# Reordering of the steady-state schedule across tensor, scalar, vector and gpsimd queues in a hand-synchronised gated delta-rule kernel

A Trainium2 kernel in raw Bass, reviewed for correctness before it was run.

## The reference

~~~python
import numpy as np
import jax
import jax.numpy as jnp
def _softmax(x, axis=-1):
    return jax.nn.softmax(x, axis=axis)
def _gelu(x):
    return jax.nn.gelu(x, approximate=True)
def _silu(x):
    return jax.nn.silu(x)
def _sigmoid(x):
    return jax.nn.sigmoid(x)
def _layernorm(x, axis=-1, eps=1e-05):
    m = jnp.mean(x, axis=axis, keepdims=True)
    v = jnp.var(x, axis=axis, keepdims=True)
    return (x - m) / jnp.sqrt(v + eps)
def _scatter_add(tgt, idx, src, axis=0):
    return tgt.at[idx].add(src)
def _segment_sum(src, seg, n):
    return jax.ops.segment_sum(src, seg, n)
kernel_name = 'mk_seq_postln_d1_jaxref_r8_1211c7'
def setup_inputs(seed: int=0):
    np.random.seed(seed)
    _w = jnp.asarray
    def _L0_attn_setup():
        import jax, jax.numpy as jnp
        import numpy as np
        from jax import lax
        HID = 256
        NVH = 32
        NKH = 16
        DK = 128
        DV = 128
        KCONV = 4
        EPS = 1e-06
        KEY_DIM = NKH * DK
        VAL_DIM = NVH * DV
        CONV_DIM = 2 * KEY_DIM + VAL_DIM
        B, S = (2, 256)
        def _l2norm(x, eps=1e-06):
            return x * lax.rsqrt(jnp.sum(x * x, axis=-1, keepdims=True) + eps)
        def _causal_depthwise_conv(x, w):
            out = lax.conv_general_dilated(x, w[:, None, :], window_strides=(1,), padding=[(KCONV - 1, 0)], dimension_numbers=('NCH', 'OIH', 'NCH'), feature_group_count=CONV_DIM)
            return out
        def _delta_rule(query, key, value, g, beta):
            q = _l2norm(query.astype(jnp.float32)) * (1.0 / np.sqrt(DK))
            k = _l2norm(key.astype(jnp.float32))
            v = value.astype(jnp.float32)
            qs = jnp.moveaxis(q, 1, 0)
            ks_ = jnp.moveaxis(k, 1, 0)
            vs = jnp.moveaxis(v, 1, 0)
            gs = jnp.moveaxis(g.astype(jnp.float32), 1, 0)
            bs = jnp.moveaxis(beta.astype(jnp.float32), 1, 0)
            state0 = jnp.zeros((q.shape[0], q.shape[2], DK, DV), jnp.float32)
            def step(state, inp):
                q_t, k_t, v_t, g_t, b_t = inp
                state = state * jnp.exp(g_t)[..., None, None]
                kv_mem = jnp.einsum('bhkv,bhk->bhv', state, k_t)
                delta = (v_t - kv_mem) * b_t[..., None]
                state = state + k_t[..., None] * delta[..., None, :]
                out = jnp.einsum('bhkv,bhk->bhv', state, q_t)
                return (state, out)
            _, outs = lax.scan(step, state0, (qs, ks_, vs, gs, bs))
            return jnp.moveaxis(outs, 0, 1)
        key = jax.random.key(seed)
        ks = jax.random.split(key, 10)
        sc = lambda fan_in: 1.0 / np.sqrt(fan_in)
        return {'hidden_states': jax.random.normal(ks[0], (B, S, HID), jnp.float32), 'Wqkv': jax.random.normal(ks[1], (CONV_DIM, HID), jnp.float32) * sc(HID), 'Wz': jax.random.normal(ks[2], (VAL_DIM, HID), jnp.float32) * sc(HID), 'Wb': jax.random.normal(ks[3], (NVH, HID), jnp.float32) * sc(HID), 'Wa': jax.random.normal(ks[4], (NVH, HID), jnp.float32) * sc(HID), 'conv_w': jax.random.normal(ks[5], (CONV_DIM, KCONV), jnp.float32) * sc(KCONV), 'dt_bias': jnp.ones((NVH,), jnp.float32), 'A_log': jnp.log(jax.random.uniform(ks[6], (NVH,), jnp.float32, 0.001, 16.0)), 'norm_w': jnp.ones((DV,), jnp.float32), 'Wout': jax.random.normal(ks[7], (HID, VAL_DIM), jnp.float32) * sc(VAL_DIM)}
    _L0_attn_in = _L0_attn_setup()
    def _L0_ffn_setup():
        import jax, jax.numpy as jnp
        import numpy as np
        key = jax.random.key(seed)
        k1, k2, k3, k4 = jax.random.split(key, 4)
        B, S, D_IN, D_OUT = (4, 512, 256, 256)
        x = jax.random.normal(k1, (B, S, D_IN), dtype=jnp.float32)
        weight = jax.random.normal(k2, (D_OUT, D_IN), dtype=jnp.float32) * 0.02
        scale_weight = jax.random.uniform(k3, (D_OUT,), dtype=jnp.float32, minval=0.5, maxval=1.5)
        bias = jax.random.normal(k4, (D_OUT,), dtype=jnp.float32) * 0.02
        return {'x': x, 'weight': weight, 'scale_weight': scale_weight, 'bias': bias}
    _L0_ffn_in = _L0_ffn_setup()
    _d = {'L0_attn_hidden_states': _L0_attn_in['hidden_states'], 'L0_attn_Wqkv': _L0_attn_in['Wqkv'], 'L0_attn_Wz': _L0_attn_in['Wz'], 'L0_attn_Wb': _L0_attn_in['Wb'], 'L0_attn_Wa': _L0_attn_in['Wa'], 'L0_attn_conv_w': _L0_attn_in['conv_w'], 'L0_attn_dt_bias': _L0_attn_in['dt_bias'], 'L0_attn_A_log': _L0_attn_in['A_log'], 'L0_attn_norm_w': _L0_attn_in['norm_w'], 'L0_attn_Wout': _L0_attn_in['Wout'], 'L0_ffn_weight': _L0_ffn_in['weight'], 'L0_ffn_scale_weight': _L0_ffn_in['scale_weight'], 'L0_ffn_bias': _L0_ffn_in['bias']}
    _x0 = _d['L0_attn_hidden_states']
    _d['L0_attn_hidden_states'] = jax.random.normal(jax.random.fold_in(jax.random.key(seed), 1), (2, 1024, 256), dtype=_x0.dtype)
    del _x0
    return _d
def reference(L0_attn_hidden_states, L0_attn_Wqkv, L0_attn_Wz, L0_attn_Wb, L0_attn_Wa, L0_attn_conv_w, L0_attn_dt_bias, L0_attn_A_log, L0_attn_norm_w, L0_attn_Wout, L0_ffn_weight, L0_ffn_scale_weight, L0_ffn_bias):
    def _L0_attn_ref(hidden_states, Wqkv, Wz, Wb, Wa, conv_w, dt_bias, A_log, norm_w, Wout):
        import jax, jax.numpy as jnp
        import numpy as np
        from jax import lax
        HID = 256
        NVH = 32
        NKH = 16
        DK = 128
        DV = 128
        KCONV = 4
        EPS = 1e-06
        KEY_DIM = NKH * DK
        VAL_DIM = NVH * DV
        CONV_DIM = 2 * KEY_DIM + VAL_DIM
        B, S = (2, 256)
        def _l2norm(x, eps=1e-06):
            return x * lax.rsqrt(jnp.sum(x * x, axis=-1, keepdims=True) + eps)
        def _causal_depthwise_conv(x, w):
            out = lax.conv_general_dilated(x, w[:, None, :], window_strides=(1,), padding=[(KCONV - 1, 0)], dimension_numbers=('NCH', 'OIH', 'NCH'), feature_group_count=CONV_DIM)
            return out
        def _delta_rule(query, key, value, g, beta):
            q = _l2norm(query.astype(jnp.float32)) * (1.0 / np.sqrt(DK))
            k = _l2norm(key.astype(jnp.float32))
            v = value.astype(jnp.float32)
            qs = jnp.moveaxis(q, 1, 0)
            ks_ = jnp.moveaxis(k, 1, 0)
            vs = jnp.moveaxis(v, 1, 0)
            gs = jnp.moveaxis(g.astype(jnp.float32), 1, 0)
            bs = jnp.moveaxis(beta.astype(jnp.float32), 1, 0)
            state0 = jnp.zeros((q.shape[0], q.shape[2], DK, DV), jnp.float32)
            def step(state, inp):
                q_t, k_t, v_t, g_t, b_t = inp
                state = state * jnp.exp(g_t)[..., None, None]
                kv_mem = jnp.einsum('bhkv,bhk->bhv', state, k_t)
                delta = (v_t - kv_mem) * b_t[..., None]
                state = state + k_t[..., None] * delta[..., None, :]
                out = jnp.einsum('bhkv,bhk->bhv', state, q_t)
                return (state, out)
            _, outs = lax.scan(step, state0, (qs, ks_, vs, gs, bs))
            return jnp.moveaxis(outs, 0, 1)
        bsz, seq_len, _ = hidden_states.shape
        mixed_qkv = jnp.einsum('bsh,ch->bcs', hidden_states, Wqkv)
        z = jnp.einsum('bsh,vh->bsv', hidden_states, Wz).reshape(bsz, seq_len, NVH, DV)
        b = jnp.einsum('bsh,nh->bsn', hidden_states, Wb)
        a = jnp.einsum('bsh,nh->bsn', hidden_states, Wa)
        mixed_qkv = jax.nn.silu(_causal_depthwise_conv(mixed_qkv, conv_w)[:, :, :seq_len])
        mixed_qkv = jnp.swapaxes(mixed_qkv, 1, 2)
        query, key_, value = jnp.split(mixed_qkv, [KEY_DIM, 2 * KEY_DIM], axis=-1)
        query = query.reshape(bsz, seq_len, NKH, DK)
        key_ = key_.reshape(bsz, seq_len, NKH, DK)
        value = value.reshape(bsz, seq_len, NVH, DV)
        beta = jax.nn.sigmoid(b)
        g = -jnp.exp(A_log.astype(jnp.float32)) * jax.nn.softplus(a.astype(jnp.float32) + dt_bias)
        rep = NVH // NKH
        query = jnp.repeat(query, rep, axis=2)
        key_ = jnp.repeat(key_, rep, axis=2)
        core = _delta_rule(query, key_, value, g, beta)
        var = jnp.mean(core * core, axis=-1, keepdims=True)
        core_n = core * lax.rsqrt(var + EPS) * norm_w
        core_n = core_n * jax.nn.silu(z.astype(jnp.float32))
        core_n = core_n.reshape(bsz, seq_len, VAL_DIM)
        return jnp.einsum('bsv,hv->bsh', core_n, Wout)
    def _L0_ffn_ref(x, weight, scale_weight, bias):
        import jax, jax.numpy as jnp
        import numpy as np
        w = weight * scale_weight[:, None]
        out = jnp.einsum('bsi,oi->bso', x, w) + bias
        return out
    x = L0_attn_hidden_states
    x = _layernorm(x + _L0_attn_ref(x, L0_attn_Wqkv, L0_attn_Wz, L0_attn_Wb, L0_attn_Wa, L0_attn_conv_w, L0_attn_dt_bias, L0_attn_A_log, L0_attn_norm_w, L0_attn_Wout), axis=-1)
    x = _layernorm(x + _L0_ffn_ref(x, L0_ffn_weight, L0_ffn_scale_weight, L0_ffn_bias), axis=-1)
    return x
_drawn_inputs = setup_inputs
def setup_inputs(seed=0):
    import zlib
    import numpy as np
    out = dict(_drawn_inputs(seed))
    spreads = {'L0_attn_dt_bias': (1.0, 0.6), 'L0_attn_norm_w': (1.0, 0.2)}
    factors = {'L0_ffn_bias': 3.28}
    for name, (base, spread) in spreads.items():
        noise = np.random.default_rng([zlib.crc32(name.encode()), seed]).standard_normal(out[name].shape)
        drawn = base * np.exp(spread * noise) if base else spread * noise
        out[name] = jnp.asarray(drawn.astype(out[name].dtype))
    for name, factor in factors.items():
        out[name] = (out[name] * factor).astype(out[name].dtype)
    return out
~~~

## The kernel before

This version passed the check below.

Parts that the change does not touch are left out, as marked.

~~~python
from contextlib import ExitStack
import numpy as np
import concourse.bass as bass
from concourse import mybir
from concourse.alu_op_type import AluOpType as ALU
F32 = mybir.dt.float32
ACT = mybir.ActivationFunctionType
P = 128
HID = 256
KT = HID // P
NB = 2
NV = 2
U = NB * NV
KH = 16
NVH = KH * NV
SEQ = 1024
NC = SEQ // P
ITEMS = KH * NC
AHEAD = 3
TAPS = 4
WIN = P + TAPS - 1
NX = NC + AHEAD
RING = 4
BLK = 16
NBLK = P // BLK
LANES = NBLK * U
TILES = 6
WCOLS = TILES * KT * P
WSLOT = WCOLS + 4 * TAPS
NSC = 5
L2_EPS = 1e-6
RMS_EPS = 1e-6
LN_EPS = 1e-5
C_ID, C_LE, C_GT, C_ONE, C_OFF, C_LOW, C_END = (
    0, P, 2 * P, 3 * P, 4 * P, 5 * P, 5 * P + BLK * BLK)
def build(nc, xwin, xtok, wall, wab, dtb, alog, normw, wout, fw, fscale, fbias, const, out):
    ctx = ExitStack()
    with ctx:
        def sb(name, shape, dt=F32):
            return ctx.enter_context(nc.sbuf_tensor(name, shape, dt))
        def sem(name):
            return ctx.enter_context(nc.semaphore(name))
# ... lines 43 to 53 left out
        zs = sb("zs", [P, RING, U, P])
        vt = sb("vt", [P, RING, U, P])
        kd = sb("kd", [P, RING, U, P])
        mp = sb("mp", [P, RING, U, 2, P])
        si = sb("si", [P, RING, NSC, U])
        tq = sb("tq", [P, RING, 4])
        moff = sb("moff", [P, 2, U, P])
        tu = sb("tu", [P, 2, 2, U, P])
# ... lines 62 to 68 left out
        ckq = sb("ckq", [P, NB, 2, P])
        cv = sb("cv", [P, NB, NV, P])
        vch = sb("vch", [P, NB, NV, P])
        gle = sb("gle", [P, U, P])
# ... lines 73 to 77 left out
        wk = sb("wk", [P, U])
        nk = sb("nk", [P, NB])
        half = sb("half", [P, U])
        mhalf = sb("mhalf", [P, U])
        n1, n1t, n2 = (sb(n, [P, U, P]) for n in ("n1", "n1t", "n2"))
        v1, v2 = sb("v1", [P, U, P]), sb("v2", [P, U, P])
        lanes = sb("lanes", [LANES, BLK, BLK])
        tl = sb("tl", [LANES, 2, BLK, BLK])
        step_ = BLK * P + BLK
        m_flat = nc.dram_tensor("m_rows", (U * NBLK * step_,), F32).ap()
# ... lines 88 to 90 left out
        from_lanes = nc.dram_tensor("from_lanes", (NBLK, 2, U, BLK, BLK), F32).ap()
# ... lines 92 to 96 left out
        eq = sb("eq", [P, NB])
        sso, var, rstd = sb("sso", [P, U]), sb("var", [P, U]), sb("rstd", [P, U])
        ps = [ctx.enter_context(nc.psum_tensor(f"bank{i}", [P, 512], F32)) for i in range(8)]
        def bank(g, a=None, b=None):
# ... lines 101 to 105 left out
        in_acc, lanes_in, lanes_via, blocks_out, blocks_via, outs = (
            sem(n) for n in "in_acc lanes_in lanes_via blocks_out blocks_via outs".split())
        (p_k, p_q, p_v0, p_v1, p_z, p_ks, p_qs, p_n, p_nt, p_n2, p_v1m, p_v2m, p_v3m, p_v4m, p_y, p_py,
         p_up, p_qkt, p_vt, p_d, p_kk, p_ot, p_wo) = (sem("pe_" + n) for n in (
            "k q v0 v1 z ks qs n nt n2 inv1 inv2 inv3 inv4 y py up qkt vt d kk ot wo").split())
        a_tap, a_thz, a_thkq, a_thv, a_n, a_nt, a_n2, a_o1, a_y, a_ss, a_sso, a_dec = (
            sem("act_" + n) for n in "tap thz thkq thv n nt n2 o1 y ss sso dec".split())
        (d_cvk, d_cvq, d_cv0, d_cv1, d_kq, d_v, d_z, d_dl, d_nt, d_v1, d_v2, d_v3, d_u, d_o, d_s, d_tq, d_rec, d_bp,
         d_wk, d_kd, d_vt, d_mp, d_var, d_on, d_og, d_acc, d_eq, d_si) = (sem("dve_" + n) for n in (
            "cvk cvq cv0 cv1 kq v z dl nt v1 v2 v3 u o s tq rec bp wk kd vt mp var on og acc eq si").split())
        d_tap = [sem(f"dve_tap_{n}") for n in ("k", "q", "v0", "v1")]
        g_le, g_off, g_pm, g_blk, g_nk, g_rstd, g_step = (
            sem("pool_" + n) for n in "le off p blk nk rstd step".split())
        pre, pre_a, pre_d, pre_p = sem("pre"), sem("pre_act"), sem("pre_dve"), sem("pre_pe")
        def wait(eng, s, value):
            if isinstance(value, int) and value <= 0:
                return
            eng.wait_ge(s, value)
        def bc(ap, at, n):
            v = ap.unsqueeze(at)
            shape = list(v.shape)
# ... lines 127 to 151 left out
        def _(sp):
# ... lines 153 to 170 left out
            def body(t, r, cx, loop):
                steady = not isinstance(t, int)
                mb, rb, rt = t + 2, (r + 2) % RING, (r + 1) % 2
                if not steady:
                    counts = count_at(t)
                (mt_m, lanes_m, solved_m, placed_m, lanes_via_m, via_m, read_m) = registers if steady else counts
                back = steady or mb > 0
                if steady or mb >= 0:
                    wait(sp, d_mp, mt_m)
                    wait(sp, lanes_in, lanes_m)
                    sp.dma_start(m_rows, mp[:, rb, :, 0, :]).then_inc(lanes_via, 16)
                if back:
                    wait(sp, g_blk, solved_m)
                    wait(sp, blocks_out, placed_m)
                    for h in range(2):
                        sp.dma_start(from_lanes[:, h].rearrange("p u a b -> u p (a b)"),
                                     tl[:, h].rearrange("l a b -> l (a b)")).then_inc(blocks_via, 16)
                if steady or mb >= 0:
                    sp.wait_ge(lanes_via, lanes_via_m)
                    sp.dma_start(lanes[:], m_diagonal).then_inc(lanes_in, 16)
                if back:
                    sp.wait_ge(blocks_via, via_m)
                    wait(sp, d_acc, read_m)
                    for p in range(NBLK):
                        sp.dma_start(tu[BLK * p:BLK * (p + 1), rt, :, :, BLK * p:BLK * (p + 1)],
                                     from_lanes[p].rearrange("h u a b -> a (h u) b")).then_inc(blocks_out, 16)
                if steady:
                    for c, up in zip(registers, count_step):
                        sp.reg_add(c, c, up)
# ... lines 200 to 211 left out
        def _(pe):
# ... lines 213 to 225 left out
            def body(t, r, cx, loop):
                steady = not isinstance(t, int)
                m1, m2, m3 = t + AHEAD, t + 1, t
                r1, r3 = (r + AHEAD) % RING, r
                e2 = (r + 1) % 2
                do2, do3 = steady or t + 1 >= 0, steady
                w = wh[:, 0:WCOLS].rearrange("p (n k c) -> p n k c", n=TILES, k=KT)
                def units(g, done, left, right):
                    for u in range(U):
                        last = nc.tensor.matmul(bank(g, U, P)[:, u], left(u), right(u), start=True, stop=True)
                    last.then_inc(done, 1)
                def project(g, n, done):
                    for k in range(KT):
                        last = nc.tensor.matmul(bank(g, NB, WIN), w[:, n, k, :], xw[:, cx, k, :, :],
                                                start=k == 0, stop=k == KT - 1)
                    last.then_inc(done, 1)
                def times_state(g, n, done):
                    for b in range(NB):
                        last = nc.tensor.matmul(bank(g, NB, 2 * P)[:, b], kq[:, r3, b, n, :],
                                                state[:, b].rearrange("p v d -> p (v d)"), start=True, stop=True)
                    last.then_inc(done, 1)
                if not steady:
                    wait(pe, a_dec, m1)
                if do3:
                    pe.wait_ge(a_nt, m3 + 1)
                    units(0, p_v1m, lambda u: n1[:, u], lambda u: tu[:, r3 % 2, 1, u])
                if steady and r == 1:
                    pe.wait_ge(in_w, loop[0] * 16 + loop[1] * 16 + 16)
                elif not steady and t == -AHEAD:
                    pe.wait_ge(in_w, 16)
                    pe.wait_ge(pre_a, 7)
                    pe.wait_ge(pre, 1)
                wait(pe, d_vt, m1)
                project(2, 0, p_k)
                wait(pe, d_mp, 4 * m1)
                project(4, 1, p_q)
                if do3:
                    pe.wait_ge(d_kd, m1)
                    pe.wait_ge(a_n2, m3 + 1)
                    pe.wait_ge(d_v1, m3 + 1)
                    units(1, p_v2m, lambda u: n2[:, u], lambda u: v1[:, u])
                    pe.wait_ge(d_on, m3 + 1)
                    times_state(5, 0, p_ks)
                    to_channels(m3)
                    pe.wait_ge(a_dec, m1)
                    pe.wait_ge(d_v2, m3 + 1)
                    units(3, p_v3m, lambda u: n2[:, u], lambda u: v2[:, u])
                    times_state(7, 1, p_qs)
                wait(pe, d_v2, m3 + 1)
                project(9, 2, p_v0)
                if do3:
                    pe.wait_ge(d_acc, m3 + 1)
                    pe.wait_ge(d_v3, m3 + 1)
                    units(6, p_v4m, lambda u: n2[:, u], lambda u: v2[:, u])
                pe.wait_ge(d_cvk, m1 + 1)
                project(10, 3, p_v1)
                pe.wait_ge(d_cvq, m1 + 1)
                zb = bank(12, U, P).rearrange("p (b v) i -> p v b i", b=NB)
                for v in range(NV):
                    for k in range(KT):
                        last = nc.tensor.matmul(zb[:, v], w[:, 4 + v, k, :], xw[:, cx, k, :, TAPS - 1:WIN],
                                                start=k == 0, stop=k == KT - 1)
                last.then_inc(p_z, 1)
                if do3:
                    pe.wait_ge(d_dl, 4 * (m3 + 1))
                    pe.wait_ge(d_u, m3 + 1)
                    units(11, p_y, lambda u: ufin[:, u], lambda u: dl[:, u])
                if do2:
                    pe.wait_ge(blocks_out, 16 * NBLK * (m2 + 1))
                    pe.wait_ge(g_off, m2 + 1)
                    units(13, p_n, lambda u: moff[:, e2, u], lambda u: tu[:, e2, 0, u])
                if do3:
                    pe.wait_ge(a_y, m3 + 1)
                    pe.wait_ge(g_pm, m3 + 1)
                    units(14, p_py, lambda u: mp[:, r3, u, 1, :], lambda u: ys[:, u])
                    pe.wait_ge(a_o1, 4 * (m3 + 1))
                    units(15, p_up, lambda u: kd[:, r3, u], lambda u: ys[:, u])
                if do2:
                    wait(pe, d_og, m3 + 1)
                    pe.wait_ge(a_n, m2 + 1)
                    for u in range(U):
                        last = nc.tensor.transpose(bank(16, U, P)[:, u], n1[:, u], ident)
                    last.then_inc(p_nt, 1)
                pe.wait_ge(d_cv0, m1 + 1)
                pe.wait_ge(d_kq, m1 + 1)
                for n in range(2 * NB):
                    last = nc.tensor.transpose(bank(17, 4, P)[:, n], kq[:, r1, n % NB, n // NB, :], ident)
                last.then_inc(p_qkt, 1)
                pe.wait_ge(d_v, m1 + 1)
                for u in range(U):
                    last = nc.tensor.transpose(bank(18, U, P)[:, u], vch[:, u // NV, u % NV, :], ident)
                last.then_inc(p_vt, 1)
                pe.wait_ge(g_le, m1 + 1)
                nc.tensor.matmul(bank(19), gt, gle[:].rearrange("p u i -> p (u i)"), start=True, stop=True).then_inc(p_d, 1)
                pe.wait_ge(d_z, m1 + 1)
                for b in range(NB):
                    last = nc.tensor.matmul(bank(20, NB, 2 * P)[:, b], kq[:, r1, b, 0, :],
                                            kq[:, r1, b].rearrange("p n i -> p (n i)"), start=True, stop=True)
                last.then_inc(p_kk, 1)
                if do2:
                    pe.wait_ge(a_n, m2 + 1)
                    pe.wait_ge(a_nt, m2 + 1)
                    units(21, p_n2, lambda u: n1t[:, u], lambda u: n1[:, u])
                if do3:
                    pe.wait_ge(d_o, m3 + 1)
                    out_project(m3, loop[0] + (1 if r else loop[1]))
            def to_channels(m):
                pe.wait_ge(d_on, m + 1)
                for u in range(U):
                    last = nc.tensor.transpose(bank(8, U, P)[:, u], os_[:, u], ident)
# ... lines 336 to 354 left out
            def rows_to_channels(c):
                pe.wait_ge(f_y, c + 1)
                wait(pe, f_tc, c - 1)
                for b in range(NB):
                    for k in range(KT):
# ... lines 360 to 363 left out
            for c in range(NC):
# ... lines 365 to 367 left out
                pe.wait_ge(f_wc, 1)
                wait(pe, f_h, c - 1)
                for b in range(NB):
                    for k in range(KT):
# ... lines 372 to 375 left out
        def _(act):
            act.wait_ge(pre_d, 3)
            nc.scalar.activation(ea, ta, ACT.Exp, scale=-1.0).then_inc(pre_a, 1)
            act.wait_ge(pre_a, 1)
            nc.scalar.activation(la, ea, ACT.Ln, bias=1.0).then_inc(pre_a, 1)
            nc.scalar.activation(eb, tb, ACT.Exp, scale=-1.0).then_inc(pre_a, 1)
            nc.scalar.activation(nega, rows[:, NVH:2 * NVH], ACT.Exp).then_inc(pre_a, 1)
            act.wait_ge(pre_p, 2)
            for n in range(3):
                nc.scalar.activation(sc[:, 0:ITEMS, 2 + n, :], ps[2 + n][:].rearrange("p (m u) -> p m u", u=U),
                                     ACT.Exp).then_inc(pre_a, 1)
            def body(t, r, cx, loop):
                steady = not isinstance(t, int)
                m1, m2, m3 = t + AHEAD, t + 1, t
                r1, r3 = (r + AHEAD) % RING, r
                do2, do3 = steady or t + 1 >= 0, steady
                taps = wh[:, WCOLS:WSLOT]
                def tap0(n, dst, g, s, before):
                    act.wait_ge(s, m1 + 1)
                    wait(act, before, m1)
                    nc.scalar.activation(dst, bank(g, NB, WIN)[:, :, 0:P], ACT.Copy,
                                         scale=taps[:, TAPS * n:TAPS * n + 1]).then_inc(a_tap, 1)
                def copy(dst, g, s, done, m, scale=1.0):
                    act.wait_ge(s, m + 1)
                    nc.scalar.activation(dst[:], bank(g, U, P), ACT.Copy, scale=scale).then_inc(done, 1)
                tap0(0, ckq[:, :, 0, :], 2, p_k, d_kq)
                tap0(1, ckq[:, :, 1, :], 4, p_q, d_kq)
                tap0(2, cv[:, :, 0, :], 9, p_v0, d_v)
                if do3:
                    act.wait_ge(p_ot, m3 + 1)
                    for u in range(U):
                        nc.scalar.activation(os_[:, u], bank(7, U, P)[:, u], ACT.Copy,
                                             scale=si[:, r3, 2, u:u + 1]).then_inc(a_o1, 1)
                tap0(3, cv[:, :, 1, :], 10, p_v1, d_v)
                act.wait_ge(d_cvk, m1 + 1)
                act.wait_ge(d_cvq, m1 + 1)
                nc.scalar.activation(kq[:, r1], ckq[:], ACT.Tanh, scale=0.5).then_inc(a_thkq, 1)
                if do3:
                    act.wait_ge(d_og, m3 + 1)
                act.wait_ge(p_z, m1 + 1)
                nc.scalar.activation(zs[:, r1], bank(12, U, P), ACT.Tanh, scale=0.5).then_inc(a_thz, 1)
                if do3:
                    copy(ys, 11, p_y, a_y, m3, -1.0)
                act.wait_ge(d_cv0, m1 + 1)
                act.wait_ge(d_cv1, m1 + 1)
                nc.scalar.activation(vch[:], cv[:], ACT.Tanh, scale=0.5).then_inc(a_thv, 1)
                if steady and r == 0:
                    with act.If(loop[1] > 0):
                        act.dma_start(wh[:], wall[loop[0] + 1]).then_inc(in_w, 16)
                if do2:
                    copy(n1, 13, p_n, a_n, m2)
                if do3:
                    act.wait_ge(d_o, m3 + 1)
                    for u in range(U):
                        nc.scalar.activation(junk[:, 4 + u], os_[:, u], ACT.Square,
                                             accum_out=sso[:, u:u + 1]).then_inc(a_sso, 1)
                if do2:
                    copy(n1t, 16, p_nt, a_nt, m2)
                act.wait_ge(p_qkt, m1 + 1)
                wait(act, d_tq, m1)
                for n in range(2 * NB):
                    nc.scalar.activation(junk[:, n], bank(17, 4, P)[:, n], ACT.Square,
                                         accum_out=ss[:, n:n + 1]).then_inc(a_ss, 1)
                act.wait_ge(p_d, m1 + 1)
                wait(act, d_mp, 4 * m1)
                nc.scalar.activation(dec[:], bank(19, U, P), ACT.Exp).then_inc(a_dec, 1)
                if do2:
                    copy(n2, 21, p_n2, a_n2, m2)
            slots(act, body)
            act.wait_ge(f_wt, 1)
            nc.scalar.activation(wfi[:].rearrange("p k o -> p (k o)"), bank(4), ACT.Copy).then_inc(f_wc, 1)
            for c in range(NC):
                act.wait_ge(f_t, c + 1)
                wait(act, f_o, c - 1)
                nc.scalar.activation(yt[c % 2], bank(c % 2, 4, P), ACT.Copy).then_inc(f_tc, 1)
        @block.vector
        def _(dve):
            nc.vector.memset(state[:], 0.0)
            nc.vector.memset(zs[:, RING - 1], 0.0).then_inc(d_acc, 1)
            nc.vector.memset(os_[:], 0.0).then_inc(d_on, 1)
            nc.vector.memset(tu[:], 0.0)
            nc.vector.memset(half[:], 0.5)
            nc.vector.memset(mhalf[:], -0.5)
            nc.vector.memset(sc[:, ITEMS:], 0.0).then_inc(pre, 1)
            dve.wait_ge(in_c, 16 * 5)
            dve.wait_ge(pre_p, 1)
            n_pre = [0]
            def step(ins):
                n_pre[0] += 1
                ins.then_inc(pre_d, 1)
            for h in range(2):
                ab = ps[h][:].rearrange("p (m n) -> p m n", m=8)
                nc.vector.tensor_tensor(tt[:, 8 * h:8 * h + 8], ab[:, :, NVH:2 * NVH], bc(rows[:, 0:NVH], 1, 8), ALU.add)
                last = nc.vector.tensor_copy(tb[:, 8 * h:8 * h + 8], ab[:, :, 0:NVH])
            step(last)
            dve.wait_ge(pre_d, 1)
            step(nc.vector.tensor_scalar(ta, tt, -1.0, None, ALU.mult))
            dve.wait_ge(pre_d, 2)
            step(nc.vector.tensor_tensor(ta, ta, tt, ALU.max))
            dve.wait_ge(pre_a, 4)
            step(nc.vector.tensor_scalar(eb, eb, 1.0, None, ALU.add))
            dve.wait_ge(pre_d, 4)
            step(nc.vector.reciprocal(eb, eb[:]))
            step(nc.vector.tensor_scalar(tt, tt, 0.0, None, ALU.max))
            dve.wait_ge(pre_d, 6)
            step(nc.vector.tensor_tensor(tt, tt, la, ALU.add))
            dve.wait_ge(pre_d, 7)
            dve.wait_ge(pre_a, 4)
            step(nc.vector.scalar_tensor_tensor(tt, tt, -1.0, bc(nega, 1, NC * NB), ALU.mult, ALU.mult))
            dve.wait_ge(pre_d, 8)
            for b in range(NB):
# ... lines 487 to 496 left out
            def body(t, r, cx, loop):
                steady = not isinstance(t, int)
                m1, m2, m3 = t + AHEAD, t + 1, t
                r1, r3 = (r + AHEAD) % RING, r
                e2 = (r + 1) % 2
                do2, do3 = steady or t + 1 >= 0, steady
                taps = wh[:, WCOLS:WSLOT]
                tiles = ((ckq[:, :, 0, :], 2, d_cvk), (ckq[:, :, 1, :], 4, d_cvq),
                         (cv[:, :, 0, :], 9, d_cv0), (cv[:, :, 1, :], 10, d_cv1))
                def conv(*steps):
                    for n, i in steps:
                        dst, g, done = tiles[n]
                        if i == 1:
                            dve.wait_ge(a_tap, 4 * m1 + n + 1)
                        else:
                            dve.wait_ge(d_tap[n], 2 * m1 + i - 1)
                        nc.vector.scalar_tensor_tensor(
                            dst, bank(g, NB, WIN)[:, :, i:i + P], taps[:, TAPS * n + i:TAPS * n + i + 1], dst,
                            ALU.mult, ALU.add).then_inc(d_tap[n] if i < TAPS - 1 else done, 1)
                def silu2(dst, x, tanh_done, done):
                    dve.wait_ge(tanh_done, m1 + 1)
                    nc.vector.scalar_tensor_tensor(dst, dst, 1.0, x, ALU.add, ALU.mult).then_inc(done, 1)
                flat = lambda ap: ap.rearrange("p a b i -> p (a b i)")
                if not steady and t == -AHEAD:
                    dve.wait_ge(pre, 1)
                    dve.wait_ge(pre_d, 16)
                nc.vector.tensor_scalar(si[:, r1], sc[:, m1], 1.0, None, ALU.mult).then_inc(d_si, 1)
                if do3:
                    dve.wait_ge(p_v1m, m3 + 1)
                    nc.vector.tensor_tensor(v1[:], tu[:, r3 % 2, 1], bank(0, U, P), ALU.subtract).then_inc(d_v1, 1)
                conv((0, 1), (0, 2))
                if do3:
                    dve.wait_ge(p_v2m, m3 + 1)
                    dve.wait_ge(d_v1, m3 + 1)
                    nc.vector.tensor_tensor(v2[:], v1[:], bank(1, U, P), ALU.add).then_inc(d_v2, 1)
                conv((0, 3), (1, 1), (1, 2), (1, 3))
                if do3:
                    dve.wait_ge(p_v3m, m3 + 1)
                    nc.vector.tensor_tensor(v2[:], v1[:], bank(3, U, P), ALU.add).then_inc(d_v3, 1)
                    dve.wait_ge(p_ks, m3 + 1)
                    for u in range(U):
                        nc.vector.scalar_tensor_tensor(dl[:, u], bank(5, U, P)[:, u], si[:, r3, 2, u:u + 1],
                                                       vt[:, r3, u], ALU.mult, ALU.subtract).then_inc(d_dl, 1)
                    gate(m3, (r + RING - 1) % RING)
                    dve.wait_ge(p_v4m, m3 + 1)
                    nc.vector.tensor_tensor(ufin[:], v1[:], bank(6, U, P), ALU.add).then_inc(d_u, 1)
                conv((2, 1), (2, 2), (3, 1), (2, 3), (3, 2), (3, 3))
                silu2(flat(kq[:, r1]), flat(ckq[:]), a_thkq, d_kq)
                silu2(zs[:, r1], bank(12, U, P), a_thz, d_z)
                wait(dve, p_vt, m1)
                silu2(flat(vch[:]), flat(cv[:]), a_thv, d_v)
                if do3:
                    dve.wait_ge(p_py, m3 + 1)
                    dve.wait_ge(a_o1, 4 * (m3 + 1))
                    nc.vector.tensor_tensor(os_[:], os_[:], bank(14, U, P), ALU.add).then_inc(d_o, 1)
                    dve.wait_ge(p_up, m3 + 1)
                    for u in range(U):
                        s_u = state[:, u // NV, u % NV]
                        nc.vector.scalar_tensor_tensor(s_u, s_u, si[:, r3, 4, u:u + 1], bank(15, U, P)[:, u],
                                                       ALU.mult, ALU.add).then_inc(d_s, 1)
                    nc.vector.tensor_scalar(eq[:], tq[:, r3, NB:2 * NB], 4 * RMS_EPS * 4 * P, None, ALU.mult).then_inc(d_eq, 1)
                    dve.wait_ge(d_eq, m3 + 1)
                    dve.wait_ge(a_sso, 4 * (m3 + 1))
                    nc.vector.scalar_tensor_tensor(by_batch(var[:]), by_batch(sso[:]), 4.0 / P, bc(eq[:], 2, NV),
                                                   ALU.mult, ALU.add).then_inc(d_var, 1)
                dve.wait_ge(a_ss, 4 * (m1 + 1))
                nc.vector.tensor_scalar(tq[:, r1], ss[:], 0.25, L2_EPS, ALU.mult, ALU.add).then_inc(d_tq, 1)
                dve.wait_ge(d_tq, m1 + 1)
                nc.vector.reciprocal(rec[:], tq[:, r1]).then_inc(d_rec, 1)
                dve.wait_ge(d_rec, m1 + 1)
                dve.wait_ge(d_si, m1 + 1)
                nc.vector.scalar_tensor_tensor(by_batch(bp[:]), bc(rec[:, 0:NB], 2, NV), 0.25, by_batch(si[:, r1, 1, :]),
                                               ALU.mult, ALU.mult).then_inc(d_bp, 1)
                dve.wait_ge(d_bp, m1 + 1)
                nc.vector.tensor_tensor(wk[:], bp[:], si[:, r1, 3, :], ALU.mult).then_inc(d_wk, 1)
                dve.wait_ge(d_wk, m1 + 1)
                dve.wait_ge(p_qkt, m1 + 1)
                nc.vector.tensor_tensor(
                    kd[:, r1].rearrange("p (b v) d -> p b v d", b=NB), bc(bank(17, 4, P)[:, 0:NB], 2, NV),
                    bc(by_batch(wk[:]), 3, P), ALU.mult).then_inc(d_kd, 1)
                dve.wait_ge(p_kk, m1 + 1)
                dve.wait_ge(a_dec, m1 + 1)
                for u in range(U):
                    nc.vector.scalar_tensor_tensor(
                        mp[:, r1, u], bank(20, 4, P)[:, 2 * (u // NV):2 * (u // NV) + 2], bp[:, u:u + 1],
                        bc(dec[:, u], 1, 2), ALU.mult, ALU.mult).then_inc(d_mp, 1)
                dve.wait_ge(p_vt, m1 + 1)
                dve.wait_ge(g_nk, m1 + 1)
                nc.vector.tensor_tensor(vt[:, r1].rearrange("p (b v) d -> p b (v d)", b=NB), bank(18, NB, 2 * P),
                                        bc(nk[:], 2, 2 * P), ALU.mult).then_inc(d_vt, 1)
                if do3:
                    dve.wait_ge(g_rstd, m3 + 1)
                    nc.vector.tensor_tensor(os_[:], os_[:], bc(rstd[:], 2, P), ALU.mult).then_inc(d_on, 1)
                    add_output(m3, loop[1] * RING + r)
            def gate(m, ring):
                dve.wait_ge(p_ot, m + 1)
                nc.vector.scalar_tensor_tensor(og[:], bank(8, U, P), nw[:, 0:1], zs[:, ring], ALU.mult, ALU.mult).then_inc(d_og, 1)
            def add_output(m, place):
                dve.wait_ge(p_wo, m + 1)
                a_c = acc[:, place].rearrange("p b h -> p (b h)")
                nc.vector.tensor_tensor(a_c, a_c, bank(22), ALU.add).then_inc(d_acc, 1)
            dve.wait_ge(f_in, 48)
            for k in range(KT):
                nc.vector.tensor_scalar(wfo[:, k], wfo[:, k], fsc[:, k:k + 1], None, ALU.mult).then_inc(f_w, 1)
            nc.vector.memset(nhalf[:], -0.5)
            dve.wait_ge(in_acc, 32)
            slots(dve, body)
            rows_ = lambda c: acc[:, (c + 1) % NC]
            part = NC * NB // 2
            def statistics(after, c):
                for b in range(NB):
                    nc.vector.bn_stats(stats[:, NB * c + b], rows_(c)[:, b]).then_inc(f_st, 1)
            def variances(after, h):
                dve.wait_ge(f_st, part * (2 * after + h + 1))
                for n in range(part * h, part * (h + 1)):
                    nc.vector.bn_aggr(mv[:, n], stats[:, n]).then_inc(f_mv, 1)
                dve.wait_ge(f_mv, part * (2 * after + h + 1))
                nc.vector.tensor_scalar(lrs[:, part * h:part * (h + 1)], mv[:, part * h:part * (h + 1), 1], LN_EPS,
                                        None, ALU.add).then_inc(f_eps, 1)
            def normalise(after, h):
                dve.wait_ge(f_rs, 2 * after + h + 1)
                for c in range(NC // 2 * h, NC // 2 * (h + 1)):
                    for b in range(NB):
                        n = NB * c + b
                        last = nc.vector.tensor_scalar(rows_(c)[:, b], rows_(c)[:, b], mv[:, n, 0:1], lrs[:, n:n + 1],
                                                       ALU.subtract, ALU.mult)
                    last.then_inc(f_y, 1)
            gate(ITEMS, RING - 1)
# ... lines 625 to 631 left out
                statistics(0, c)
            variances(0, 1)
            normalise(0, 0)
            normalise(0, 1)
            for c in range(NC):
                dve.wait_ge(f_o, c + 1)
                dve.wait_ge(f_b, c + 1)
                a_c = rows_(c).rearrange("p b h -> p (b h)")
                nc.vector.tensor_tensor(a_c, a_c, bank(2 + c % 2), ALU.add).then_inc(f_h, 1)
                dve.wait_ge(f_h, c + 1)
                statistics(1, c)
                if c == NC // 2 - 1:
                    variances(1, 0)
                elif c == NC // 2:
                    normalise(1, 0)
            variances(1, 1)
            normalise(1, 1)
        @block.gpsimd
        def _(pool):
            steps = 2 + 2 * (BLK - 2)
            def body(t, r, cx, loop):
                steady = not isinstance(t, int)
                m1, mb, m3 = t + AHEAD, t + 2, t
                r1, rb, r3 = (r + AHEAD) % RING, (r + 2) % RING, r
                eb_ = (r + 2) % 2
                def key_norm():
                    pool.wait_ge(d_tq, m1 + 1)
                    wait(pool, d_vt, m1)
                    nc.gpsimd.tensor_tensor(nk[:], tq[:, r1, 0:NB], half[:, 0:NB], ALU.pow).then_inc(g_nk, 1)
                def output_norm():
                    if steady:
                        pool.wait_ge(d_var, m3 + 1)
                        nc.gpsimd.tensor_tensor(rstd[:], var[:], mhalf[:], ALU.pow).then_inc(g_rstd, 1)
                pool.wait_ge(d_si, m1 + 1)
                wait(pool, p_d, m1)
                nc.gpsimd.tensor_tensor(gle[:], bc(si[:, r1, 0, :], 2, P), bc(le, 1, U), ALU.mult).then_inc(g_le, 1)
                if steady or mb >= 0:
                    wait(pool, d_mp, 4 * (mb + 1))
                    wait(pool, p_nt, mb - 1)
                    nc.gpsimd.tensor_tensor(moff[:, eb_], mp[:, rb, :, 0, :], bc(off, 1, U), ALU.mult).then_inc(g_off, 1)
                    nc.gpsimd.tensor_tensor(mp[:, rb, :, 1, :], mp[:, rb, :, 1, :], bc(le, 1, U), ALU.mult).then_inc(g_pm, 1)
                    pool.wait_ge(lanes_in, 16 * (mb + 1))
                    wait(pool, blocks_via, 32 * mb)
                    done = 0
                    def own():
                        pool.wait_ge(g_step, steps * mb + done)
                    low = cst[0:LANES, C_LOW:C_END].rearrange("p (a b) -> p a b", a=BLK)
                    all1 = bc(cst[0:LANES, C_ONE:C_ONE + BLK], 1, BLK)
                    one = cst[0:LANES, C_ONE:C_ONE + BLK]
                    nc.gpsimd.tensor_tensor(tl[:, 0], lanes[:].rearrange("p a b -> p b a"), low, ALU.mult).then_inc(g_step, 1)
                    done += 1
                    own()
                    diagonal = tl[:, 0].rearrange("p a b -> p (a b)")[:, 0::BLK + 1]
                    nc.gpsimd.tensor_tensor(diagonal, one, one, ALU.mult).then_inc(g_step, 1)
                    done += 1
                    for j in range(1, BLK - 1):
                        n = BLK - 1 - j
                        part = prod[:, 0:n * j].rearrange("p (i c) -> p i c", i=n)
                        own()
                        nc.gpsimd.tensor_tensor(part, bc(lanes[:, j, j + 1:], 2, j), bc(tl[:, 0, j, 0:j], 1, n),
                                                ALU.mult).then_inc(g_step, 1)
                        done += 1
                        own()
                        nc.gpsimd.tensor_tensor(tl[:, 0, j + 1:, 0:j], tl[:, 0, j + 1:, 0:j], part,
                                                ALU.subtract).then_inc(g_step, 1)
                        done += 1
                    key_norm()
                    own()
                    nc.gpsimd.tensor_tensor(tl[:, 1], tl[:, 0].rearrange("p a b -> p b a"), all1, ALU.mult).then_inc(g_blk, 1)
                else:
                    key_norm()
                output_norm()
            slots(pool, body)
            part = NC * NB // 2
            def inverse_root(after, h):
                pool.wait_ge(f_eps, 2 * after + h + 1)
                v = lrs[:, part * h:part * (h + 1)]
                nc.gpsimd.tensor_tensor(v, v, nhalf[:, 0:part], ALU.pow).then_inc(f_rs, 1)
            inverse_root(0, 0)
            inverse_root(0, 1)
            for c in range(NC):
                pool.wait_ge(f_t, c + 1)
                nc.gpsimd.tensor_tensor(acc[:, (c + 1) % NC], acc[:, (c + 1) % NC], bc(brow[:], 1, NB),
                                        ALU.add).then_inc(f_b, 1)
                if c == NC // 2:
                    inverse_root(1, 0)
            inverse_root(1, 1)
    return nc
def constants():
    i = np.arange(P)
    c = np.zeros((P, C_END), np.float32)
    c[:, C_ID:C_ID + P] = np.eye(P)
    c[:, C_LE:C_LE + P] = i[:, None] <= i[None, :]
    c[:, C_GT:C_GT + P] = i[:, None] > i[None, :]
    c[:, C_ONE:C_ONE + P] = 1
    c[:, C_OFF:C_OFF + P] = (i[:, None] // BLK) < (i[None, :] // BLK)
    j = np.arange(BLK)
    c[:, C_LOW:C_END] = -(j[:, None] > j[None, :]).astype(np.float32).reshape(1, -1)
    return c
def kernel(L0_attn_hidden_states, L0_attn_Wqkv, L0_attn_Wz, L0_attn_Wb, L0_attn_Wa, L0_attn_conv_w, L0_attn_dt_bias,
# ... lines 732 to 764 left out
    args = {n: nc.dram_tensor(n, a.shape, mybir.dt.from_np(a.dtype), kind="ExternalInput").ap() for n, a in arrays.items()}
    out = nc.dram_tensor("out", (NB, SEQ, HID), F32, kind="ExternalOutput").ap()
# ... lines 767 to 770 left out
~~~

## The change

The change shortens the critical path of each trip by issuing work as soon as its operands exist. On the tensor engine the key-state product moves ahead of the second inverse step, the query-state product follows the transposes directly, and the last value projection moves ahead of the fourth inverse step. The scalar engine scales the query output before the third tap. The vector engine spreads convolution taps between the inverse steps and writes `vt` before `mp`, and the gpsimd norm code becomes straight-line code after the block solve.

~~~diff
--- before.py
+++ after.py
@@ -259,27 +259,27 @@
                 project(2, 0, p_k)
                 wait(pe, d_mp, 4 * m1)
                 project(4, 1, p_q)
                 if do3:
+                    pe.wait_ge(d_on, m3 + 1)
+                    times_state(5, 0, p_ks)
                     pe.wait_ge(d_kd, m1)
                     pe.wait_ge(a_n2, m3 + 1)
                     pe.wait_ge(d_v1, m3 + 1)
                     units(1, p_v2m, lambda u: n2[:, u], lambda u: v1[:, u])
-                    pe.wait_ge(d_on, m3 + 1)
-                    times_state(5, 0, p_ks)
                     to_channels(m3)
+                    times_state(7, 1, p_qs)
                     pe.wait_ge(a_dec, m1)
                     pe.wait_ge(d_v2, m3 + 1)
                     units(3, p_v3m, lambda u: n2[:, u], lambda u: v2[:, u])
-                    times_state(7, 1, p_qs)
                 wait(pe, d_v2, m3 + 1)
                 project(9, 2, p_v0)
+                pe.wait_ge(d_cvk, m1 + 1)
+                project(10, 3, p_v1)
                 if do3:
                     pe.wait_ge(d_acc, m3 + 1)
                     pe.wait_ge(d_v3, m3 + 1)
                     units(6, p_v4m, lambda u: n2[:, u], lambda u: v2[:, u])
-                pe.wait_ge(d_cvk, m1 + 1)
-                project(10, 3, p_v1)
                 pe.wait_ge(d_cvq, m1 + 1)
                 zb = bank(12, U, P).rearrange("p (b v) i -> p v b i", b=NB)
                 for v in range(NV):
                     for k in range(KT):
@@ -399,14 +399,14 @@
                     act.wait_ge(s, m + 1)
                     nc.scalar.activation(dst[:], bank(g, U, P), ACT.Copy, scale=scale).then_inc(done, 1)
                 tap0(0, ckq[:, :, 0, :], 2, p_k, d_kq)
                 tap0(1, ckq[:, :, 1, :], 4, p_q, d_kq)
-                tap0(2, cv[:, :, 0, :], 9, p_v0, d_v)
                 if do3:
                     act.wait_ge(p_ot, m3 + 1)
                     for u in range(U):
                         nc.scalar.activation(os_[:, u], bank(7, U, P)[:, u], ACT.Copy,
                                              scale=si[:, r3, 2, u:u + 1]).then_inc(a_o1, 1)
+                tap0(2, cv[:, :, 0, :], 9, p_v0, d_v)
                 tap0(3, cv[:, :, 1, :], 10, p_v1, d_v)
                 act.wait_ge(d_cvk, m1 + 1)
                 act.wait_ge(d_cvq, m1 + 1)
                 nc.scalar.activation(kq[:, r1], ckq[:], ACT.Tanh, scale=0.5).then_inc(a_thkq, 1)
@@ -428,15 +428,15 @@
                     act.wait_ge(d_o, m3 + 1)
                     for u in range(U):
                         nc.scalar.activation(junk[:, 4 + u], os_[:, u], ACT.Square,
                                              accum_out=sso[:, u:u + 1]).then_inc(a_sso, 1)
-                if do2:
-                    copy(n1t, 16, p_nt, a_nt, m2)
                 act.wait_ge(p_qkt, m1 + 1)
                 wait(act, d_tq, m1)
                 for n in range(2 * NB):
                     nc.scalar.activation(junk[:, n], bank(17, 4, P)[:, n], ACT.Square,
                                          accum_out=ss[:, n:n + 1]).then_inc(a_ss, 1)
+                if do2:
+                    copy(n1t, 16, p_nt, a_nt, m2)
                 act.wait_ge(p_d, m1 + 1)
                 wait(act, d_mp, 4 * m1)
                 nc.scalar.activation(dec[:], bank(19, U, P), ACT.Exp).then_inc(a_dec, 1)
                 if do2:
@@ -523,25 +523,29 @@
                 nc.vector.tensor_scalar(si[:, r1], sc[:, m1], 1.0, None, ALU.mult).then_inc(d_si, 1)
                 if do3:
                     dve.wait_ge(p_v1m, m3 + 1)
                     nc.vector.tensor_tensor(v1[:], tu[:, r3 % 2, 1], bank(0, U, P), ALU.subtract).then_inc(d_v1, 1)
-                conv((0, 1), (0, 2))
+                conv((0, 1), (0, 2), (0, 3), (1, 1))
                 if do3:
                     dve.wait_ge(p_v2m, m3 + 1)
                     dve.wait_ge(d_v1, m3 + 1)
                     nc.vector.tensor_tensor(v2[:], v1[:], bank(1, U, P), ALU.add).then_inc(d_v2, 1)
-                conv((0, 3), (1, 1), (1, 2), (1, 3))
-                if do3:
-                    dve.wait_ge(p_v3m, m3 + 1)
-                    nc.vector.tensor_tensor(v2[:], v1[:], bank(3, U, P), ALU.add).then_inc(d_v3, 1)
                     dve.wait_ge(p_ks, m3 + 1)
                     for u in range(U):
                         nc.vector.scalar_tensor_tensor(dl[:, u], bank(5, U, P)[:, u], si[:, r3, 2, u:u + 1],
                                                        vt[:, r3, u], ALU.mult, ALU.subtract).then_inc(d_dl, 1)
+                conv((1, 2))
+                if do3:
+                    dve.wait_ge(p_v3m, m3 + 1)
+                    nc.vector.tensor_tensor(v2[:], v1[:], bank(3, U, P), ALU.add).then_inc(d_v3, 1)
+                conv((1, 3))
+                if do3:
                     gate(m3, (r + RING - 1) % RING)
+                conv((2, 1))
+                if do3:
                     dve.wait_ge(p_v4m, m3 + 1)
                     nc.vector.tensor_tensor(ufin[:], v1[:], bank(6, U, P), ALU.add).then_inc(d_u, 1)
-                conv((2, 1), (2, 2), (3, 1), (2, 3), (3, 2), (3, 3))
+                conv((2, 2), (3, 1), (2, 3), (3, 2), (3, 3))
                 silu2(flat(kq[:, r1]), flat(ckq[:]), a_thkq, d_kq)
                 silu2(zs[:, r1], bank(12, U, P), a_thz, d_z)
                 wait(dve, p_vt, m1)
                 silu2(flat(vch[:]), flat(cv[:]), a_thv, d_v)
@@ -573,18 +577,18 @@
                 dve.wait_ge(p_qkt, m1 + 1)
                 nc.vector.tensor_tensor(
                     kd[:, r1].rearrange("p (b v) d -> p b v d", b=NB), bc(bank(17, 4, P)[:, 0:NB], 2, NV),
                     bc(by_batch(wk[:]), 3, P), ALU.mult).then_inc(d_kd, 1)
+                dve.wait_ge(p_vt, m1 + 1)
+                dve.wait_ge(g_nk, m1 + 1)
+                nc.vector.tensor_tensor(vt[:, r1].rearrange("p (b v) d -> p b (v d)", b=NB), bank(18, NB, 2 * P),
+                                        bc(nk[:], 2, 2 * P), ALU.mult).then_inc(d_vt, 1)
                 dve.wait_ge(p_kk, m1 + 1)
                 dve.wait_ge(a_dec, m1 + 1)
                 for u in range(U):
                     nc.vector.scalar_tensor_tensor(
                         mp[:, r1, u], bank(20, 4, P)[:, 2 * (u // NV):2 * (u // NV) + 2], bp[:, u:u + 1],
                         bc(dec[:, u], 1, 2), ALU.mult, ALU.mult).then_inc(d_mp, 1)
-                dve.wait_ge(p_vt, m1 + 1)
-                dve.wait_ge(g_nk, m1 + 1)
-                nc.vector.tensor_tensor(vt[:, r1].rearrange("p (b v) d -> p b (v d)", b=NB), bank(18, NB, 2 * P),
-                                        bc(nk[:], 2, 2 * P), ALU.mult).then_inc(d_vt, 1)
                 if do3:
                     dve.wait_ge(g_rstd, m3 + 1)
                     nc.vector.tensor_tensor(os_[:], os_[:], bc(rstd[:], 2, P), ALU.mult).then_inc(d_on, 1)
                     add_output(m3, loop[1] * RING + r)
@@ -653,16 +657,8 @@
                 steady = not isinstance(t, int)
                 m1, mb, m3 = t + AHEAD, t + 2, t
                 r1, rb, r3 = (r + AHEAD) % RING, (r + 2) % RING, r
                 eb_ = (r + 2) % 2
-                def key_norm():
-                    pool.wait_ge(d_tq, m1 + 1)
-                    wait(pool, d_vt, m1)
-                    nc.gpsimd.tensor_tensor(nk[:], tq[:, r1, 0:NB], half[:, 0:NB], ALU.pow).then_inc(g_nk, 1)
-                def output_norm():
-                    if steady:
-                        pool.wait_ge(d_var, m3 + 1)
-                        nc.gpsimd.tensor_tensor(rstd[:], var[:], mhalf[:], ALU.pow).then_inc(g_rstd, 1)
                 pool.wait_ge(d_si, m1 + 1)
                 wait(pool, p_d, m1)
                 nc.gpsimd.tensor_tensor(gle[:], bc(si[:, r1, 0, :], 2, P), bc(le, 1, U), ALU.mult).then_inc(g_le, 1)
                 if steady or mb >= 0:
@@ -694,14 +690,16 @@
                         own()
                         nc.gpsimd.tensor_tensor(tl[:, 0, j + 1:, 0:j], tl[:, 0, j + 1:, 0:j], part,
                                                 ALU.subtract).then_inc(g_step, 1)
                         done += 1
-                    key_norm()
                     own()
                     nc.gpsimd.tensor_tensor(tl[:, 1], tl[:, 0].rearrange("p a b -> p b a"), all1, ALU.mult).then_inc(g_blk, 1)
-                else:
-                    key_norm()
-                output_norm()
+                pool.wait_ge(d_tq, m1 + 1)
+                wait(pool, d_vt, m1)
+                nc.gpsimd.tensor_tensor(nk[:], tq[:, r1, 0:NB], half[:, 0:NB], ALU.pow).then_inc(g_nk, 1)
+                if steady:
+                    pool.wait_ge(d_var, m3 + 1)
+                    nc.gpsimd.tensor_tensor(rstd[:], var[:], mhalf[:], ALU.pow).then_inc(g_rstd, 1)
             slots(pool, body)
             part = NC * NB // 2
             def inverse_root(after, h):
                 pool.wait_ge(f_eps, 2 * after + h + 1)
~~~

## The check

The check is the build for the chip, then a run in the instruction-level simulator with its race detector on. The run must end, and the outputs must be finite and agree with the reference within bounds. The ways it can end:

A. it passes
B. a data race: two accesses to the same memory (SBUF, PSUM or DRAM) that nothing orders, a PSUM bank conflict among them
C. a semaphore race: a wait that different increments can meet, or an increment or clear that is not ordered with a wait and can change what the wait sees
D. deadlock or hang: instructions wait on each other for ever, whether the build finds the cycle, the simulator stops, or the run times out
E. NaN or inf turns up in an output or on the way
F. wrong values: finite, but they differ from the reference by more than the check allows
G. a read of memory that was never written or still holds another tile's data, or an access out of bounds
H. the build refuses the kernel: no space, an operand or instruction that the hardware rules do not allow, or a check of the builder such as low-precision accumulation
I. the chip stops the program with an error

## The review, before the run

The body of `bank(g)` is left out, but the old waits show that it maps g to g mod 8. `d_vt` guards 2 after 18, `d_mp` guards 4 after 20, `a_dec` guards 3 after 19, and `d_acc` guards 6 after 22. Every moved instruction must therefore keep two orderings: its reader after its writer, and its bank's previous reader before its write.

**Bank 7, query-state product (least trusted).**
- The writer is `times_state(7, 1, p_qs)` on PE. The reader is ACT's `activation(os_[:, u], bank(7, U, P)[:, u], ...)`.
- The visible code never waits on `p_qs`, and the whole ACT body is shown.
- The old order was safe through a side effect. `tap0(2, ..., 9, p_v0, d_v)` ran first, and PE issues `project(9, 2, p_v0)` after `times_state(7)`, so `p_v0 >= m1+1` covered bank 7.
- The new order puts that tap after the read. What remains is `act.wait_ge(p_ot, m3 + 1)`, which protects `os_` from being overwritten before the bank-8 transposes read it.
- PE now runs `to_channels(m3)` and then `times_state(7, 1, p_qs)`. `p_ot` therefore fires just before the bank-7 matmuls, and ACT, having finished taps 0 and 1, is probably already waiting.
- At t=0, `p_ot >= 1` releases ACT while PE writes 2 x 256 columns of the bank ACT reads. The old contents are group 15 of the previous trip, or nothing this pipeline wrote on the first trip.
- The Trainium skill's PSUM page says a TensorE write and a ScalarE access to one bank and quadrant together are a collision.

**Bank 5, key-state product.**
- The previous occupant is group 21, read by ACT's `copy(n2, 21, p_n2, a_n2, m2)`, the last ACT instruction of the trip.
- The old code had `pe.wait_ge(a_n2, m3 + 1)` before `times_state(5)`. The new code issues the product above that wait.
- At t=0 the earlier PE waits are `a_nt >= 1`, `d_vt >= 3`, `d_mp >= 12` and `d_on >= 1`. The memset already satisfies the last.
- `a_nt` and `a_dec` (reached through `d_mp`) both come before the n2 copy in ACT's queue. The `d_vt` and `d_on` chains do not include `a_n2`. Nothing orders the copy before the overwrite. Four `mp` instructions probably hide it in time, but that is not an order.

**Checked and found safe.**
- `times_state(5)` operands: `d_on >= m3+1` follows the previous `d_s`, so `state` is final. It also covers bank 7 after group 15.
- Bank 0/8: `d_v1` is waited before `to_channels`.
- Bank 1 after 17: `d_kd` is still waited before `units(1)`, and `d_kd` follows `a_ss`.
- Bank 10 after 2: `d_cvk` moved together with `project(10)`.
- Bank 6 after 22: `d_acc` still precedes `units(6)`.
- Bank 13 after 5: `d_dl >= 4*(m3+1)` stands.
- `v2` is rewritten only after `p_v3m`.
- The `conv` counts hold. ACT still increments `a_tap` in order 0, 1, 2, 3, each `d_tap[n]` gets two increments per trip, and every accumulation keeps its order.
- Moving `n1t` after the squares is safe: `p_qkt` does not need `a_nt`, and bank 0 is still protected by `a_nt` at `units(0)`.
- `vt` before `mp`: `g_nk` needs `d_tq` and the solve of item t+2, which uses the previous trip's `mp`. There is no cycle.
- Pool: `nk` after `g_blk` keeps `d_tq` and `wait(pool, d_vt, m1)`.
- Deadlock: PE waits for `d_cvk` before `units(6)`, and DVE finishes tap (0,3) before it needs `p_v4m`. `conv((2, 1))` needs tap 2, which needs `p_v0`, issued before `units(6)`. All of these progress.
- Shapes, dtypes and arithmetic are unchanged.

Two PSUM accesses lost their ordering, and the bank-7 one should overlap in real timing too. A race detector should report one of them before values are compared. A read of an unwritten bank 7 on the first trip is the main alternative.

A 3%, B 88%, C 1%, D 1%, E 1%, F 2%, G 3%, H 0.5%, I 0.5%.

Forecast: B

## The result

The version failed with a data race.

~~~text
PsumBankConflict: PSUM bank conflict (core 0): PE WRITE(bank5) and the earlier Activation READ(bank5) both use PSUM bank 5, partitions 0-31, and nothing orders them: the earlier instruction is Activation instruction #46 and engine PE is only synchronized with Activation instructions through #45. Two engines may not access one 2048-byte PSUM bank within the same 32-partition quadrant at the same time, reads included and whether or not their bytes overlap (here partitions 0-127 on Activation and 0-127 on PE): the bank is one single-ported RAM per partition and the hardware does not arbitrate. On trn2 the NEFF runs to completion and NRT reports TRAINIUM_NC_ERROR_TYPE_PSUM_COLLISION (NRT_EXEC_COMPLETED_WITH_ERR, code 1004), a colliding read can return corrupted data and a colliding Activation or DVE write is mostly dropped; measured for every pairing of a PE write, an Activation read or write and a DVE read or write in one block, clean across quadrants and across banks. Order the two with a semaphore wait, or put them on different banks. (neuron-cc's scheduler fences such pairs, in a pass concourse does not run; Tile serializes the accesses to each PSUM bank.)
Prior Instruction I-1229 : ACT Activation wait:S[pe_n2]>=1 out=[dt.float32@n2_set:[[512, 128], [1, 512]]] in=[dt.float32@bank5_set:[[512, 128], [1, 512]], 0, 1, 0] func=ActivationFunctionType.Copy  update:S[act_n2]++1
Current Instruction I-435 :  PE Matmult wait:S[dve_on]>=R[PE_tmp_403] out=[dt.float32@bank5_set:[[512, 128], [1, 256]]] in=[dt.float32@state_set:[[512, 128], [1, 256]], dt.float32@kq_set:[[2048, 128], [1, 128]]] start_tensor_calc=True stop_tensor_calc=True tile_size=(128, 128) tile_position=(0, 0) 
~~~

## The repair

A later version passed the same check. Against the failing version:

~~~diff
--- before.py
+++ after.py
@@ -255,18 +255,19 @@
                     pe.wait_ge(in_w, 16)
                     pe.wait_ge(pre_a, 7)
                     pe.wait_ge(pre, 1)
                 wait(pe, d_vt, m1)
                 project(2, 0, p_k)
                 wait(pe, d_mp, 4 * m1)
                 project(4, 1, p_q)
                 if do3:
                     pe.wait_ge(d_on, m3 + 1)
+                    pe.wait_ge(a_n2, m3 + 1)
                     times_state(5, 0, p_ks)
                     pe.wait_ge(d_kd, m1)
                     pe.wait_ge(a_n2, m3 + 1)
                     pe.wait_ge(d_v1, m3 + 1)
                     units(1, p_v2m, lambda u: n2[:, u], lambda u: v1[:, u])
                     to_channels(m3)
                     times_state(7, 1, p_qs)
                     pe.wait_ge(a_dec, m1)
                     pe.wait_ge(d_v2, m3 + 1)
@@ -396,18 +397,19 @@
                     nc.scalar.activation(dst, bank(g, NB, WIN)[:, :, 0:P], ACT.Copy,
                                          scale=taps[:, TAPS * n:TAPS * n + 1]).then_inc(a_tap, 1)
                 def copy(dst, g, s, done, m, scale=1.0):
                     act.wait_ge(s, m + 1)
                     nc.scalar.activation(dst[:], bank(g, U, P), ACT.Copy, scale=scale).then_inc(done, 1)
                 tap0(0, ckq[:, :, 0, :], 2, p_k, d_kq)
                 tap0(1, ckq[:, :, 1, :], 4, p_q, d_kq)
                 if do3:
                     act.wait_ge(p_ot, m3 + 1)
+                    act.wait_ge(p_qs, m3 + 1)
                     for u in range(U):
                         nc.scalar.activation(os_[:, u], bank(7, U, P)[:, u], ACT.Copy,
                                              scale=si[:, r3, 2, u:u + 1]).then_inc(a_o1, 1)
                 tap0(2, cv[:, :, 0, :], 9, p_v0, d_v)
                 tap0(3, cv[:, :, 1, :], 10, p_v1, d_v)
                 act.wait_ge(d_cvk, m1 + 1)
                 act.wait_ge(d_cvq, m1 + 1)
                 nc.scalar.activation(kq[:, r1], ckq[:], ACT.Tanh, scale=0.5).then_inc(a_thkq, 1)
                 if do3:
~~~

## Which parts matter

Each of these was run through the same check:

- only the part of the repair at lines 264 to 264 (from `times_state(5, 0, p_ks)`) of the failing version: read memory that it had not written, or went out of bounds ("RuntimeError: Attempt to read data for psum tensor bank7 (id: 8) accessed memory that's uninitialized")
- only the part of the repair at lines 405 to 405 (from `for u in range(U):`) of the failing version: failed with a data race, as before

## Why

Two PSUM reads by ACT lost their ordering when PE and ACT instructions moved. The tool stopped on the bank-5 one.

**Bank 5, the reported conflict.** The prior instruction waits on `pe_n2` >= 1 and copies bank 5 to `n2`. That is `copy(n2, 21, p_n2, a_n2, m2)` with m2 = 0, so trip t = -1. Group 21 and group 5 share bank 5. The current instruction multiplies `kq` and `state` into bank 5 behind a register wait on `dve_on`. That is the first matmul of `times_state(5, 0, p_ks)`, first reached in steady code at t = 0.

The instruction numbers agree. Before the loop ACT issues 7 activations. Trips -3 and -2 issue 12 each: 4 taps, 3 tanh, 4 squares and 1 exp. Trip -1 issues 15, because `n1`, `n1t` and `n2` join. The total is 7 + 12 + 12 + 15 = 46, so #46 is the `n2` copy and #45 is the exp into `dec`.

At t = 0 PE passes `wait(pe, d_mp, 4 * m1)`, which is `d_mp` >= 12. DVE wrote that `mp` after `dve.wait_ge(a_dec, m1 + 1)`, so PE knows of ACT work through #45 and no further. The moved `pe.wait_ge(d_on, m3 + 1)` asks for 1, which the initial memset of `os_` already gives.

In the version before, `pe.wait_ge(a_n2, m3 + 1)` stood ahead of `units(1, ...)`, and `times_state(5, ...)` came after both. The change put the matmuls ahead of that wait.

**Bank 7, behind it.** ACT reads `bank(7, U, P)[:, u]` after the waits of taps 0 and 1 and `act.wait_ge(p_ot, m3 + 1)`, none of which needs the product. Before the change `tap0(2, ..., 9, p_v0, d_v)` stood ahead of that read. PE issues `project(9, 2, p_v0)` after `times_state(7, 1, p_qs)`, so the wait on `p_v0` covered bank 7 by accident. With the tap moved below the read, no wait ahead of the read in the ACT body covers the product, and nothing in that body waits on `p_qs`.

**The repair.** `pe.wait_ge(a_n2, m3 + 1)` before `times_state(5, ...)` orders the copy before the overwrite, since `a_n2` is raised by the copy itself. `act.wait_ge(p_qs, m3 + 1)` orders the last query-state matmul before the scaling, since that matmul raises `p_qs`. Both state orderings that the program needs, so they cure the fault and do not merely silence the detector.

The runs of parts show that both are needed. With only the `a_n2` line the bank-5 report is gone, and the run fails reading uninitialised `bank7`. With only the `p_qs` line it still fails with a data race. The full message of that run is not printed, but the `a_n2` line is what it lacks.

No other line of the change needed altering: the moved taps, the `vt` write before `mp`, the `n1t` copy and the straight-line gpsimd code all remain in the version that passed. The second `a_n2` wait, before `units(1, ...)`, is now redundant; removing it is not run.

**Not settled.** The evidence does not show how far the two bank-5 accesses were apart in time. What later trips would read from bank 7 without the `p_qs` wait is also not run; by the code it could be the state update that group 15 left in that bank.

## On a chip

Yes, potentially: the Trainium skill's PSUM page says a TensorE write overlapping a ScalarE read in one bank and quadrant raises `PSUM_COLLISION`, ends with status 1004, and mostly returns wrong data to the reader. Whether the bank-5 pair would overlap in time on a chip is not shown. The early bank-7 read rests on the code and the simulator's uninitialised read: ACT could scale whatever the bank held before the product arrived.

## The review in hindsight

The forecast was right, and the deciding step was asking of each moved instruction which wait had protected its bank's previous reader. For bank 5 the review found that the chains PE had passed reach `a_dec` but not the `n2` copy. The tool says the same: synchronised through #45, copy at #46.

The review did not say which fault would be reported first. It called bank 7 least trusted and the one that "should overlap in real timing too", and said of bank 5 that the four `mp` instructions "probably" hide it. The conflict report speaks of missing order, not of a measured overlap, and bank 5 comes first in PE order, so it was the likelier first report.

On bank 7 the missing `p_qs` wait was identified correctly. With bank 5 alone repaired, the failure there appeared as an uninitialised read, which the review had named as the main alternative.

## What to carry to other kernels

When an instruction moves earlier past a semaphore wait, check every bank and buffer it touches against that wait, including the bank's previous reader under another group number. A wait placed for one operand may also be the only thing that orders a later bank reuse, as `a_n2` did here. When a consumer moves earlier, look for a wait on its own producer's semaphore: the bank-7 read had relied on a later projection's semaphore, and moving one tap removed that. After one ordering is repaired, look for the next, since the first report hid a second fault.
